# A change to a kernel

A Trainium2 kernel in raw Bass for eight cores. Each change is traced through the code before it is run; then its result is given, and at the end why.

## The inputs

From the reference program:

~~~python
kernel_name = 'mk_prb_d1_jaxref_1024_84a341'
def setup_inputs(seed: int = 0):
    np.random.seed(seed)
    _w = jnp.asarray
    def _L0_attn_setup():
        import jax, jax.numpy as jnp
        import numpy as np
        SCALE = 1024 ** (-0.5)
        key = jax.random.key(seed)
        ks = jax.random.split(key, 5)
        b, s, d = (4, 4096, 1024)
        x = jax.random.normal(ks[0], (b, s, d), dtype=jnp.float32)
        w_std = (2.0 / (d + d)) ** 0.5
        Wq = jax.random.normal(ks[1], (d, d), dtype=jnp.float32) * w_std
        Wk = jax.random.normal(ks[2], (d, d), dtype=jnp.float32) * w_std
        Wv = jax.random.normal(ks[3], (d, d), dtype=jnp.float32) * w_std
        Wr = jax.random.normal(ks[4], (d, d), dtype=jnp.float32) * w_std
        return {'x': x, 'Wq': Wq, 'Wk': Wk, 'Wv': Wv, 'Wr': Wr}
    _L0_attn_in = _L0_attn_setup()
    def _L0_ffn_setup():
        import jax, jax.numpy as jnp
        import numpy as np
        HIDDEN = 1024
        INNER = 4096
        def _weight_quant(w):
            scale = 1.0 / jnp.clip(jnp.mean(jnp.abs(w)), 1e-05)
            wq = jnp.clip(jnp.round(w * scale), -1.0, 1.0) / scale
            return w + jax.lax.stop_gradient(wq - w)
        def _act_quant(x):
            scale = 127.0 / jnp.clip(jnp.max(jnp.abs(x), axis=-1, keepdims=True), 1e-05)
            xq = jnp.clip(jnp.round(x * scale), -128.0, 127.0) / scale
            return x + jax.lax.stop_gradient(xq - x)
        def _bitlinear(x, w):
            return jnp.einsum('bsi,oi->bso', _act_quant(x), _weight_quant(w))
        key = jax.random.key(seed)
        k0, k1, k2, k3 = jax.random.split(key, 4)
        x = jax.random.normal(k0, (4, 2048, HIDDEN), dtype=jnp.float32)
        w_gate = jax.random.normal(k1, (INNER, HIDDEN), dtype=jnp.float32) / np.sqrt(HIDDEN)
        w_up = jax.random.normal(k2, (INNER, HIDDEN), dtype=jnp.float32) / np.sqrt(HIDDEN)
        w_down = jax.random.normal(k3, (HIDDEN, INNER), dtype=jnp.float32) / np.sqrt(INNER)
        return {'x': x, 'w_gate': w_gate, 'w_up': w_up, 'w_down': w_down}
    _L0_ffn_in = _L0_ffn_setup()
    _d = {
        "L0_attn_x": _L0_attn_in["x"],
        "L0_attn_Wq": _L0_attn_in["Wq"],
        "L0_attn_Wk": _L0_attn_in["Wk"],
        "L0_attn_Wv": _L0_attn_in["Wv"],
        "L0_attn_Wr": _L0_attn_in["Wr"],
        "L0_ffn_w_gate": _L0_ffn_in["w_gate"],
        "L0_ffn_w_up": _L0_ffn_in["w_up"],
        "L0_ffn_w_down": _L0_ffn_in["w_down"],
    }
    _x0 = _d["L0_attn_x"]
    _d["L0_attn_x"] = jax.random.normal(jax.random.fold_in(jax.random.key(seed), 1), (16, 2048, 1024), dtype=_x0.dtype)
    del _x0
    return _d
~~~

## The kernel

This version passes the check below. Parts that the changes do not touch are left out, as marked.

~~~python
import numpy as np
import concourse.bass as bass
import concourse.mybir as mybir
from concourse.bass_utils import run_bass_kernel_spmd
from contextlib import ExitStack
F32 = mybir.dt.float32
BF16 = mybir.dt.bfloat16
FP16 = mybir.dt.float16
FP8 = mybir.dt.float8e4
I32 = mybir.dt.int32
I16 = mybir.dt.int16
AF = mybir.ActivationFunctionType
ALU = mybir.AluOpType
AX = mybir.AxisListType
B = 2
S = 2048
D = 1024
I = 4096
TP = 128
NTB = S // TP
NT = B * NTB
NP = NT // 2
ND = 4
FPAIR = ND // 2
SCALE = float(D) ** -0.5
EPS = 1e-5
KB = 1024
NCONST = 4
EVENTS = """iota consts
# ... lines 30 to 44 left out
def build_nc():
    nc = bass.Bass("TRN2", target_bir_lowering=False, dynamic_dma_scratch_size=2048)
    x_h = nc.dram_tensor("x", [NT * TP, D], F32, kind="ExternalInput").ap()
    wq_h = nc.dram_tensor("wq", [D, D], F32, kind="ExternalInput").ap()
    wk_h = nc.dram_tensor("wk", [D, D], F32, kind="ExternalInput").ap()
    wvT_h = nc.dram_tensor("wvT", [D, D], F32, kind="ExternalInput").ap()
    wr_h = nc.dram_tensor("wr", [D, D], F32, kind="ExternalInput").ap()
    wgT_h = nc.dram_tensor("wgT", [D, I], F32, kind="ExternalInput").ap()
    wuT_h = nc.dram_tensor("wuT", [D, I], F32, kind="ExternalInput").ap()
    wdT_h = nc.dram_tensor("wdT", [I, D], F32, kind="ExternalInput").ap()
    y_h = nc.dram_tensor("y", [NT * TP, D], F32, kind="ExternalOutput").ap()
    hq_h = nc.dram_tensor("hq_s", [NT * TP, I], FP16, kind="Internal").ap()
    wd_s = nc.dram_tensor("wd_s", [128, 7 * 16 * 512], FP8, kind="Internal").ap()
    def sb(name, shape, dtype, off_kb):
        return nc.alloc_sbuf_tensor_at(name, shape, dtype, offset=int(off_kb * KB)).ap()
    def cut(ap, n, size):
        return [ap[:, i * size:(i + 1) * size] for i in range(n)]
    ident = sb("ident", [128, 128], BF16, 2.25)
# ... lines 63 to 75 left out
    def column(name, i):
        return sb(name, [128, NT], F32, 4.96875 + 0.125 * i)
    lnv, rstd, qneg, qsum, qrec = [column(n, i) for i, n in enumerate(
        ("lnv", "rstd", "qneg", "qsum", "qrec"))]
    pneg, psum_, prec, xmax, xinv, xsc = [column(n, 5 + i) for i, n in enumerate(
        ("pneg", "psum_", "prec", "xmax", "xinv", "xsc"))]
# ... lines 82 to 86 left out
    wq_sb = sb("wq_sb", [128, 8 * D], BF16, 40.25)
    xn16 = cut(sb("xn16", [128, 2 * D], BF16, 56.25), 2, D)
    xnT = cut(sb("xnT", [128, NT * D], BF16, 72.25), NT, D)
    gT1, gT3, gT2, gnT4 = cut(sb("gT", [128, 4 * 8192], FP8, 72.25), 4, 8192)
    dring = cut(sb("dring", [128, 4 * D], F32, 104.25), 4, D)
    stage = cut(sb("stage", [128, 2 * 4096], FP8, 120.25), 2, 4096)
    wk_sb = [sb("wk0_sb", [128, 8 * D], BF16, 136.25), sb("wk1_sb", [128, 8 * D], BF16, 72.25)]
    key_home = [sb("gk0", [128, D], F32, 136.25), sb("gk1", [128, D], F32, 148.25)]
    wring = cut(sb("wring", [128, 8 * D], F32, 152.25), 8, D)
# ... lines 96 to 98 left out
    gqbc = sb("gqbc", [128, D], F32, 202.25)
    e_sb = sb("e_sb", [128, D], F32, 206.25)
    w2 = cut(sb("w2", [128, 2 * D], BF16, 210.25), 2, D)
    h_sb = cut(sb("h_sb", [128, 2 * I], F32, 136.25), 2, I)
    hq = cut(sb("hq", [128, 4 * D], FP16, 168.25), 4, D)
# ... lines 104 to 113 left out
    vring = cut(sb("vring", [128, 2 * D], F32, 32.25), 2, D)
    wvT_sb = sb("wvT_sb", [128, 8 * D], BF16, 104.25)
    wr_sb = sb("wr_sb", [128, 8 * D], BF16, 120.25)
    wc_sb = [sb("wc0_sb", [128, 8 * D], BF16, 72.25), sb("wc1_sb", [128, 8 * D], BF16, 152.25)]
    jring = [sb("jring%d" % i, [128, D], F32, off) for i, off in enumerate(
        (214.25, 218.25, 168.25, 172.25))]
    jring0 = jring[0:2] + xres[2:4]
    xnr = cut(sb("xnr", [128, 2 * D], BF16, 202.25), 2, D)
    xt = cut(sb("xt", [128, 4 * D], BF16, 206.25), 4, D)
    P01 = nc.alloc_psum_tensor("P01", [128, D], F32).ap()
    P23 = nc.alloc_psum_tensor("P23", [128, D], F32).ap()
    P45 = nc.alloc_psum_tensor("P45", [128, D], F32).ap()
    P6 = nc.alloc_psum_tensor("P6", [128, D], BF16).ap()
    P7 = nc.alloc_psum_tensor("P7", [128, D], BF16).ap()
    P6f, P7f = P6.bitcast(F32), P7.bitcast(F32)
    pair = [P01, P23]
    tbank = [P6, P7]
    def rows(t):
        return slice(t * TP, (t + 1) * TP)
    def half(ap, i):
        return ap[:, i * 512:(i + 1) * 512]
    def blk(ap, k):
        return ap[:, k * 128:(k + 1) * 128]
    def col(ap, t):
        return ap[:, t:t + 1]
    def on_slot(n, t):
        return 16 * (t // n + 1)
    def in_blocks(ap, n):
        return ap.rearrange("p (k r) -> p k r", k=n)
    bank11, bank12, bank21 = half(P01, 0), half(P01, 1), half(P23, 0)
    bankE, bankB = half(P45, 0), P6f
    side = [half(P23, 1), half(P45, 1), P7f]
    def rounded_through(t):
        if t < 2:
            return 0
        if t < 9:
            return t - 1
        if t < 15:
            return 7 + ((t - 8) * 10) // 6
        return 17 + ((t - 14) * 47 + 16) // 17
    def rounds_of(t):
        return range(rounded_through(t - 1), rounded_through(t))
    def rounded(n):
        return (("rndg", "rndu")[n // 32], n % 32)
# ... lines 158 to 172 left out
    PIECES = piece_order()
    POS = {p: i for i, p in enumerate(PIECES)}
    SLOT, BEFORE, USES = [], [], []
# ... lines 176 to 183 left out
    def piece_src(p):
        kind, k = p
        if kind == "wq":
            return wq_h[(k % 8) * 128:(k % 8 + 1) * 128, :]
        if kind == "wk":
            return wk_h[(k % 8) * 128:(k % 8 + 1) * 128, :]
        w = wgT_h if kind in ("absg", "rndg") else wuT_h
        return w[(k % 8) * 128:(k % 8 + 1) * 128, (k // 8) * D:(k // 8 + 1) * D]
    def piece_freed(p):
        kind, k = p
        return {"wq": ("cv_wq", k + 1), "wk": ("cv_wk", k + 1),
                "absg": ("wabs_g", k + 1), "absu": ("wabs_u", k + 1),
                "rndg": ("tern", k + 1), "rndu": ("tern", 32 + k + 1)}[kind]
    def piece_at(p):
        i = POS[p]
        return wring[SLOT[i]], "w_ld%d" % SLOT[i], 16 * USES[i]
    def dpiece(j):
        k = j if j < 32 else (j - 32) // 2 + 16 * (j % 2)
        return wdT_h[k * 128:(k + 1) * 128, :]
    def dpiece_freed(j):
        return ("wabs_d", j + 1) if j < 32 else ("dcap", j - 31)
    VALUE = [("wv", k) for k in range(8)] + [("wr", k) for k in range(8)]
    JOINT = [("wq", k) for k in range(8)] + [("wr", 8 + k) for k in range(8)]
    JOINT += [("wq", 8 + k) for k in range(8)]
    VFIRST = 36
    JPOS = {p: i for i, p in enumerate(JOINT)}
    def joint_src(p):
        kind, k = p
        w = {"wv": wvT_h, "wr": wr_h, "wq": wq_h}[kind]
        return w[(k % 8) * 128:(k % 8 + 1) * 128, :]
    def joint_freed(p):
        kind, k = p
        return {"wv": ("cv_wv", k + 1), "wr": ("cv_wr", k + 1),
                "wq": ("wc%d" % (k // 8), 2 * (k % 8) + 2)}[kind]
    def joint_at(p):
        if p in VALUE:
            i = VALUE.index(p)
            return vring[i % 2], "v_ld%d" % (i % 2), 16 * (i // 2 + 1)
        i = JPOS[p]
        return (jring0 if i < 8 else jring)[i % 4], "j_ld%d" % (i % 4), 16 * (i // 4 + 1)
    def quad(p, c):
        return [(2 * p, c), (2 * p + 1, c + 4), (2 * p + 1, c), (2 * p, c + 4)]
# ... lines 226 to 229 left out
    HI = {key: i + 1 for i, key in enumerate(chunks)}
    NUP = len(chunks) - 8 * ND
    def quantised_beside(p, c):
        first = 2 * p - 1 if p == FPAIR else 2 * p - 2
        return [(t, c) for t in range(first, 2 * p)]
# ... lines 235 to 238 left out
    QI = {key: i for i, key in enumerate(pieces)}
    def stored(t):
        return [("hq_st%d" % (QI[(t, c)] % 4), 16 * (QI[(t, c)] // 4 + 1)) for c in range(4)]
    def parts_of(p):
        return [("E", 2 * p + 1, 1), ("E", 2 * p + 1, 0), ("P", 2 * p, 0), ("P", 2 * p + 1, 1),
                ("P", 2 * p + 1, 0), ("P", 2 * p, 1)]
    def mixes_of(p):
        return [("M", 2 * p + j // 2, j % 2) for j in range(4)]
# ... lines 247 to 250 left out
    YA = {key: i + 1 for i, key in enumerate(added)}
    EARLIER, last_of = {}, {}
    for kind, t, i in added:
        EARLIER[(kind, t, i)] = last_of.get((t, i), 0)
        last_of[(t, i)] = YA[(kind, t, i)]
    def halves(ap, n):
        return ap.rearrange("p (a n) -> p a n", a=2)[:, :, n * 512:(n + 1) * 512]
    def xpart(p, i):
        return xset[p % 2][:, i * 512:(i + 1) * 512]
    def hpart(p, i):
        home = (hrow[p % 2] + [hsum[p % 2]])[i // 2]
        return home[:, (i % 2) * 2048:(i % 2 + 1) * 2048]
    with ExitStack() as stack:
        M = {n: stack.enter_context(nc.semaphore(n)) for n in EVENTS}
# ... lines 265 to 267 left out
            def pieces_through(p):
                while pos[0] <= POS[p]:
                    i = pos[0]
                    if BEFORE[i] >= 0:
                        name, value = piece_freed(PIECES[BEFORE[i]])
                        e.wait_ge(M[name], value)
                    e.dma_start(out=wring[SLOT[i]], in_=piece_src(PIECES[i])).then_inc(
                        M["w_ld%d" % SLOT[i]], 16)
                    pos[0] += 1
            def x_again(t):
                if t >= 4:
                    e.wait_ge(M["xv"], t - 3)
                elif t == 0:
                    e.wait_ge(M["xn16"], NT)
                e.dma_start(out=xring[t % 4], in_=x_h[rows(t), :]).then_inc(
                    M["xq_ld%d" % (t % 4)], 16)
            def turn_xi(t):
                p = t // 2
                e.wait_ge(M["xi"], t + 1)
                if t in (2, 3):
                    e.wait_ge(M["k_sum"], NT)
                elif 4 <= t < 8:
                    e.wait_ge(M["gu"], 16 * (p - 1))
                elif t >= 8:
                    e.wait_ge(M["up"], 16 * (p - 1 - FPAIR))
                out = xset[p % 2][:, (t % 2) * D:(t % 2 + 1) * D]
                e.dma_start_transpose(out=in_blocks(out, 8), in_=xi[t % 2]).then_inc(
                    M["xiT%d" % (t % 2)], 16)
            def down_piece(j):
                if j >= 4:
                    name, value = dpiece_freed(j - 4)
                    e.wait_ge(M[name], value)
                elif j == 0:
                    e.wait_ge(M["k"], 24)
                e.dma_start(out=dring[j % 4], in_=dpiece(j)).then_inc(M["d_ld%d" % (j % 4)], 16)
            def hq_store(t, c):
                n = QI[(t, c)]
                e.wait_ge(M["hq"], n + 1)
                e.dma_start(out=halves(hq_h[rows(t), :], c), in_=in_blocks(hq[n % 4], 2)).then_inc(
                    M["hq_st%d" % (n % 4)], 16)
            def wd_store(k):
                e.wait_ge(M["dT"], 4 * (k + 1))
                out = wd_s.rearrange("p (b k n) -> p b k n", b=7, k=16)[:, :, k, :]
                e.dma_start(out=out, in_=in_blocks(stage[k % 2][:, 0:7 * 512], 7)).then_inc(
                    M["wd_st%d" % (k % 2)], 16)
            def wd_load(b):
                e.dma_start(out=wdb[b][:], in_=wd_s[:, b * 8192:(b + 1) * 8192]).then_inc(
                    M["wd_ld%d" % b], 16)
# ... lines 316 to 329 left out
            def x_rest(t):
                if t >= 4:
                    e.wait_ge(M["y_st%d" % (t % 4)], on_slot(4, t - 4))
                elif t == 0:
                    e.wait_ge(M["up"], NUP)
                elif t == 2:
                    e.wait_ge(M["wc0"], 16)
                e.dma_start(out=xres[t % 4], in_=x_h[rows(t), :]).then_inc(
                    M["xr_ld%d" % (t % 4)], 16)
            def value_load(i):
                if i >= 2:
                    name, value = joint_freed(VALUE[i - 2])
                    e.wait_ge(M[name], value)
                elif i == 0:
                    e.wait_ge(M["gu"], 8 * ND)
                    e.wait_ge(M["gT"], 16)
                e.dma_start(out=vring[i % 2], in_=joint_src(VALUE[i])).then_inc(
                    M["v_ld%d" % (i % 2)], 16)
            def turn_xn(t):
                e.wait_ge(M["xnr"], t + 1)
                if t >= 4:
                    e.wait_ge(M["mix"], 2 * (t - 3))
                elif t == 0:
                    e.wait_ge(M["up"], NUP)
                e.dma_start_transpose(out=in_blocks(xt[t % 4], 8), in_=xnr[t % 2]).then_inc(
                    M["xt_ld%d" % (t % 4)], 16)
# ... lines 356 to 441 left out
        def vector_prog(e):
# ... lines 443 to 447 left out
            def moments(t):
                xb = xring[t % 4]
                e.wait_ge(M["x_ld%d" % (t % 4)], on_slot(4, t))
                for i in range(2):
                    e.bn_stats(bnst[t % 2][:, 6 * i:6 * i + 6], half(xb, i)).then_inc(M["bn"], 1)
                e.wait_ge(M["bn"], 2 * t + 2)
                e.bn_aggr(mv[:, 2 * t:2 * t + 2], bnst[t % 2]).then_inc(M["mv"], 1)
            def normalise(t):
                e.wait_ge(M["rstd"], t + 1)
                if t >= 2:
                    e.wait_ge(M["tn"], t - 1)
                e.tensor_scalar(xn16[t % 2], xring[t % 4], col(mv, 2 * t), col(rstd, t),
                                ALU.subtract, ALU.mult).then_inc(M["xn16"], 1)
            def query_in(k):
                slot, sem, value = piece_at(("wq", k))
                e.wait_ge(M[sem], value)
                e.tensor_scalar_mul(wq_sb[:, k * D:(k + 1) * D], slot, SCALE).then_inc(M["cv_wq"], 1)
            def query_max(t):
                e.wait_ge(M["q"], t + 1)
                e.reduce_max(col(qneg, t), pair[t % 2][:], axis=AX.X,
                             negate=True).then_inc(M["q_max"], 1)
            def query_weighted(t):
                e.wait_ge(M["q_exp"], t + 1)
                e.reciprocal(col(qrec, t), col(qsum, t)).then_inc(M["q_rec"], 1)
                e.wait_ge(M["q_rec"], t + 1)
                if t >= 2:
                    e.wait_ge(M["q_sum"], t - 1)
                e.scalar_tensor_tensor(w2[t % 2], pair[t % 2][:], col(qrec, t), e_sb[:],
                                       ALU.mult, ALU.mult).then_inc(M["q_w2"], 1)
            def key_max(t):
                e.wait_ge(M["k"], t + 1)
                e.reduce_max(col(pneg, t), pair[t % 2][:], axis=AX.X,
                             negate=True).then_inc(M["p_max"], 1)
            def key_weighted(t):
                e.wait_ge(M["p_exp"], t + 1)
                e.reciprocal(col(prec, t), col(psum_, t)).then_inc(M["p_rec"], 1)
                e.wait_ge(M["p_rec"], t + 1)
                if t >= 2:
                    e.wait_ge(M["k_sum"], t - 1)
                else:
                    e.wait_ge(M["q_sum"], NT)
                e.scalar_tensor_tensor(w2[t % 2], pair[t % 2][:], col(prec, t), e_sb[:],
                                       ALU.mult, ALU.mult).then_inc(M["p_w2"], 1)
            def weight_sum(i):
                e.wait_ge(M[("wabs_g", "wabs_u", "wabs_d")[i]], 32)
                e.reduce_sum(col(wred, i), wsum[:, 32 * i:32 * i + 32],
                             axis=AX.X).then_inc(M["ws_red"], 1)
            def weight_mean(i):
                e.wait_ge(M["ws_mm"], i + 1)
                e.tensor_scalar(col(wmean, i), P7f[:, 0:1], 1.0 / (I * D), 1e-5, ALU.mult,
                                ALU.max).then_inc(M["ws_mean"], 1)
                e.wait_ge(M["ws_mean"], i + 1)
                e.reciprocal(col(winv, i), col(wmean, i)).then_inc(M["ws_inv"], 1)
            def ternary(n):
                kind, k = rounded(n)
                slot, _, _ = piece_at((kind, k))
                kk, cq = k % 8, k // 8
                if kind == "rndg":
                    b = ((0, 3), (1, 2))[kk // 4][cq // 2]
                    c = b * 8192 + (kk % 4) * 2048 + (cq % 2) * D
                    home = wg8[:, c:c + D]
                else:
                    home = wu8[:, kk * I + cq * D:kk * I + (cq + 1) * D]
                    if k == 0:
                        e.wait_ge(M["cv_wk"], 16)
                e.wait_ge(M["t_round"], n + 1)
                e.tensor_scalar(home, slot.bitcast(I32), 1.0, -1.0, ALU.min, ALU.max,
                                saturate=False).then_inc(M["tern"], 1)
            def key_total(b):
                e.wait_ge(M["gk_mm"], b + 1)
                e.tensor_scalar_mul(gkcol[:, 8 * b:8 * b + 8], P6f[:, 0:8],
                                    1.0 / SCALE).then_inc(M["gk_col"], 1)
                e.wait_ge(M["gk_col"], b + 1)
            def rows_normal(t):
                e.wait_ge(M["xq_ld%d" % (t % 4)], on_slot(4, t))
                e.tensor_scalar(xring[t % 4], xring[t % 4], col(mv, 2 * t), col(rstd, t),
                                ALU.subtract, ALU.mult).then_inc(M["xn"], 1)
            def rows_max(t):
                e.wait_ge(M["xn"], t + 1)
                e.reduce_max(col(xmax, t), xring[t % 4], axis=AX.X,
                             apply_absolute_value=True).then_inc(M["xm"], 1)
            def rows_scale(t):
                e.wait_ge(M["xm"], t + 1)
                e.tensor_scalar(col(xinv, t), col(xmax, t), 1e-5, 1.0 / 127.0, ALU.max,
                                ALU.mult).then_inc(M["xinv"], 1)
                e.wait_ge(M["xinv"], t + 1)
                e.reciprocal(col(xsc, t), col(xinv, t)).then_inc(M["xs"], 1)
                e.tensor_scalar_mul(cgu[:, 2 * t:2 * t + 2], wmean[:, 0:2],
                                    col(xinv, t)).then_inc(M["cgu"], 1)
            def rows_whole(t):
                e.wait_ge(M["xv"], t + 1)
                e.tensor_copy(xi[t % 2], xi[t % 2].bitcast(I16)).then_inc(M["xi"], 1)
            def row_sums(p):
                a11, a12, a21, a22, s1, s2, s3, s4 = [xpart(p, i) for i in range(8)]
                n = 4 * (p - FPAIR)
                for i in range(2):
                    e.wait_ge(M["xiT%d" % i], on_slot(2, 2 * p + i))
                e.tensor_tensor(s1, a21, a22, ALU.add).then_inc(M["xS"], 1)
                e.tensor_tensor(s3, a11, a21, ALU.subtract).then_inc(M["xS"], 1)
                e.wait_ge(M["xS"], n + 1)
                e.tensor_tensor(s2, s1, a11, ALU.subtract).then_inc(M["xS"], 1)
                e.wait_ge(M["xS"], n + 3)
                e.tensor_tensor(s4, a12, s2, ALU.subtract).then_inc(M["xS"], 1)
            def gate_block(n):
# ... lines 552 to 558 left out
                if i == 0:
                    e.tensor_tensor(t1, b12, b11, ALU.subtract,
                                    saturate=False).then_inc(M["gT"], 1)
                elif i == 1:
                    e.tensor_tensor(t3, b22, b12, ALU.subtract,
                                    saturate=False).then_inc(M["gT"], 1)
                elif i == 2:
                    e.wait_ge(M["gT"], 4 * k + 1)
                    e.tensor_tensor(t2, b22, t1, ALU.subtract,
                                    saturate=False).then_inc(M["gT"], 1)
                else:
                    e.wait_ge(M["gT"], 4 * k + 3)
                    e.tensor_tensor(nt4, b21, t2, ALU.subtract,
# ... lines 572 to 585 left out
                if t + 3 < NT:
                    normalise(t + 3)
                if t + 4 < NT:
                    moments(t + 4)
                query_weighted(t)
            weight_sum(0)
            done = [0]
            def ternaries(count):
                for n in range(done[0], count):
                    ternary(n)
                done[0] = max(done[0], count)
            for t in range(NT):
                key_max(t)
                if t == 1:
                    weight_mean(0)
                if t == 11:
                    weight_mean(1)
                ternaries(rounded_through(t - 1))
                key_weighted(t)
                ternaries(rounded_through(t) - 1)
                if t == 10:
                    weight_sum(1)
                if t == 19:
                    key_total(0)
                if t in (24, 27):
                    rows_normal((t - 24) // 3)
                if t in (25, 28):
                    rows_max((t - 25) // 3)
                    rows_scale((t - 25) // 3)
                if t in (26, 29):
                    rows_whole((t - 26) // 3)
            ternaries(64)
            def hidden(t, jj, bank, g):
                n = HI[(t, jj)]
                e.wait_ge(M["g"], n)
                if t >= ND:
                    e.wait_ge(M["up"], n - 8 * ND)
                if t >= 2:
                    e.wait_ge(M["hv"], QI[(t - 2, jj % 4)] + 1)
                e.scalar_tensor_tensor(h_sb[t % 2][:, jj * 512:(jj + 1) * 512], bank,
                                       col(cgu, 2 * t + 1), g, ALU.mult,
                                       ALU.mult).then_inc(M["h"], 1)
            def hidden_max(t, c):
                e.wait_ge(M["h"], max(HI[(t, c)], HI[(t, c + 4)]))
                i = 4 * (t % 2) + c
                e.tensor_reduce(hm8[:, i:i + 1], halves(h_sb[t % 2], c), axis=AX.XY, op=ALU.max,
                                apply_absolute_value=True).then_inc(M["hm"], 1)
            def hidden_scale(t):
                i = 4 * (t % 2)
                e.wait_ge(M["hm"], 4 * (t + 1) if t < ND else 8 * (t // 2) + 8)
                e.reduce_max(col(hmax, t), hm8[:, i:i + 4], axis=AX.X).then_inc(M["hx"], 1)
                e.wait_ge(M["hx"], t + 1)
                e.tensor_scalar(col(hinv, t), col(hmax, t), 1e-5, 1.0 / 127.0, ALU.max,
                                ALU.mult).then_inc(M["hinv"], 1)
                e.wait_ge(M["hinv"], t + 1)
                e.reciprocal(col(hsc, t), col(hinv, t)).then_inc(M["hs"], 1)
            def hidden_whole(t, c):
                n = QI[(t, c)]
                e.wait_ge(M["hv"], n + 1)
                e.tensor_copy(hq[n % 4], hq[n % 4].bitcast(I16)).then_inc(M["hq"], 1)
            for t in range(ND):
                for jj in range(8):
                    n = 8 * t + jj
                    hidden(t, jj, half(P23, jj % 2), g_sb[jj % 2])
                    if n == 1:
                        key_total(1)
                    if t and 1 <= jj < 5:
                        hidden_whole(t - 1, jj - 1)
# ... lines 654 to 669 left out
            def down_cap(i):
                k, r = i // 2, i % 2
                e.wait_ge(M["d_round"], i + 1)
                if k >= 2 and r == 0:
                    e.wait_ge(M["wd_st%d" % (k % 2)], 16 * (k // 2))
                out = stage[k % 2].rearrange("p (b n) -> p b n", b=8)
                out = out[:, 3:7:3, :] if r else out[:, 0:8:7, :]
                e.tensor_scalar(out, in_blocks(dring[i % 4].bitcast(I32), 2), 1.0, -1.0, ALU.min,
                                ALU.max, saturate=False).then_inc(M["dcap"], 1)
            def gate_sum(p, c, event, bank, product, slot):
                n = 4 * (p - FPAIR) + c + 1
                e.wait_ge(M["gE"], n)
                e.wait_ge(M[product], n)
                e.tensor_tensor(g_sb[slot], bank, ge[:], ALU.add).then_inc(M[event], 1)
            for p in range(FPAIR, NP):
                t0, t1 = 2 * p, 2 * p + 1
# ... lines 686 to 726 left out
            def hidden_sums(p):
                a11, a12, a21, a22, s1, s2 = [hpart(p, i) for i in range(6)]
                for i in range(2):
                    e.wait_ge(M["hqT%d" % (2 * (p % 2) + i)], on_slot(2, p))
                if p == 0:
                    e.wait_ge(M["h"], len(chunks))
                e.tensor_tensor(s1, a21, a22, ALU.add).then_inc(M["dS"], 1)
                e.wait_ge(M["dS"], 3 * p + 1)
                e.tensor_tensor(a21, a11, a21, ALU.subtract).then_inc(M["dS"], 1)
                e.tensor_tensor(s2, s1, a11, ALU.subtract).then_inc(M["dS"], 1)
            def hidden_sum4(p):
                e.wait_ge(M["dP1"], p + 1)
                e.wait_ge(M["dS"], 3 * p + 3)
                e.tensor_tensor(hpart(p, 0), hpart(p, 1), hpart(p, 5),
                                ALU.subtract).then_inc(M["dS4"], 1)
            def rows_again(t):
                e.wait_ge(M["xr_ld%d" % (t % 4)], on_slot(4, t))
                if t >= 2:
                    e.wait_ge(M["xt_ld%d" % ((t - 2) % 4)], on_slot(4, t - 2))
                else:
                    e.wait_ge(M["xiT%d" % t], on_slot(2, NT - 2 + t))
                e.tensor_scalar(xnr[t % 2], xres[t % 4], col(mv, 2 * t), col(rstd, t),
                                ALU.subtract, ALU.mult).then_inc(M["xnr"], 1)
                e.tensor_scalar_mul(col(cdv, t), col(hinv, t), wmean[:, 2:3]).then_inc(M["cd"], 1)
            def add_part(key, bank, event, p):
                kind, t, i = key
                e.wait_ge(M[event], p + 1)
                e.wait_ge(M["cd"], t + 1)
                e.wait_ge(M["xnr"], t + 1)
                if EARLIER[key]:
                    e.wait_ge(M["ya"], EARLIER[key])
                xr = half(xres[t % 4], i)
                e.scalar_tensor_tensor(xr, bank, col(cdv, t), xr, ALU.mult,
                                       ALU.add).then_inc(M["ya"], 1)
            def add_mix(t, i):
                n = 2 * t + i
                e.wait_ge(M["mix"], n + 1)
                if EARLIER[("M", t, i)]:
                    e.wait_ge(M["ya"], EARLIER[("M", t, i)])
                xr = half(xres[t % 4], i)
                e.tensor_tensor(xr, xr, side[n % 3], ALU.add).then_inc(M["ya"], 1)
            def joint_out(b, m):
                slot, sem, value = joint_at(("wq", 8 * b + m))
                e.wait_ge(M[sem], value)
                for i in range(2):
                    e.wait_ge(M["wp%d" % b], 2 * m + i + 1)
                    e.tensor_tensor(half(wc_sb[b][:, m * D:(m + 1) * D], i), half(slot, i),
                                    side[i], ALU.add).then_inc(M["wc%d" % b], 1)
# ... lines 775 to 810 left out
        def scalar_prog(e):
            e.preload_act_table_set("natural_log_exp_and_others")
            last_abs = [None]
            def x_load(t):
                if t >= 4:
                    e.wait_ge(M["xn16"], t - 3)
                e.dma_start(out=xring[t % 4], in_=x_h[rows(t), :]).then_inc(
                    M["x_ld%d" % (t % 4)], 16)
            def inv_std(t):
                e.wait_ge(M["mv"], t + 1)
                e.activation(col(lnv, t), col(mv, 2 * t + 1), AF.Ln,
                             bias=epsv[:, 0:1]).then_inc(M["ln"], 1)
                e.wait_ge(M["ln"], t + 1)
                e.activation(col(rstd, t), col(lnv, t), AF.Exp, scale=-0.5).then_inc(M["rstd"], 1)
            def rows_out(t):
                e.wait_ge(M["tn"], t + 1)
                e.copy(xnT[t], tbank[t % 2][:]).then_inc(M["xnT"], 1)
            def query_exp(t):
                e.wait_ge(M["q_max"], t + 1)
                if t >= 1:
                    e.wait_ge(M["q_w2"], t)
                e.activation(e_sb[:], pair[t % 2][:], AF.Exp, bias=col(qneg, t),
                             accum_out=col(qsum, t)).then_inc(M["q_exp"], 1)
            def key_exp(t):
                e.wait_ge(M["p_max"], t + 1)
                if t >= 1:
                    e.wait_ge(M["p_w2"], t)
                else:
                    e.wait_ge(M["q_w2"], NT)
                e.activation(e_sb[:], pair[t % 2][:], AF.Exp, bias=col(pneg, t),
                             accum_out=col(psum_, t)).then_inc(M["p_exp"], 1)
            def query_total(b):
                e.wait_ge(M["q_sum"], NTB * (b + 1))
                if b:
                    e.wait_ge(M["cv_wk"], 8)
                e.copy(gqbc[:], P45[:]).then_inc(M["gq"], 1)
            def key_row(b):
                e.wait_ge(M["k_sum"], NTB * (b + 1))
                e.copy(key_home[b][0:1, :], P45[0:1, :]).then_inc(M["gk_row"], 1)
            def sum_abs(kind, n):
                name = ("wabs_g", "wabs_u", "wabs_d")[kind]
                if kind < 2:
                    slot, sem, value = piece_at((("absg", "absu")[kind], n))
                else:
                    slot, sem, value = dring[n % 4], "d_ld%d" % (n % 4), 16 * (n // 4 + 1)
                e.wait_ge(M[sem], value)
                if last_abs[0]:
                    e.wait_ge(M[last_abs[0][0]], last_abs[0][1])
                e.activation(junk[:], slot, AF.Abs,
                             accum_out=col(wsum, 32 * kind + n)).then_inc(M[name], 1)
                last_abs[0] = (name, n + 1)
            def round_piece(n):
                slot, sem, value = piece_at(rounded(n))
                e.wait_ge(M["ws_inv"], n // 32 + 1)
                e.wait_ge(M[sem], value)
                e.activation(slot.bitcast(I32), slot, AF.Copy,
                             scale=col(winv, n // 32)).then_inc(M["t_round"], 1)
            def rows_up(t):
                e.wait_ge(M["xs"], t + 1)
                if t >= 2:
                    e.wait_ge(M["xiT%d" % (t % 2)], on_slot(2, t - 2))
                elif t == 0:
                    e.wait_ge(M["cv_wk"], 16)
                e.activation(xi[t % 2].bitcast(I16), xring[t % 4], AF.Copy,
                             scale=col(xsc, t)).then_inc(M["xv"], 1)
# ... lines 876 to 891 left out
                if t + 2 < NT:
                    rows_out(t + 2)
                if t + 7 < NT:
                    x_load(t + 7)
                if t + 4 < NT:
                    inv_std(t + 4)
                sum_abs(0, t)
                if 3 <= t < 31 and t % 2 == 1:
                    sum_abs(1, (t - 3) // 2)
            for t in range(NT):
                if t == 1:
                    query_total(1)
                if t == 17:
                    key_row(0)
                key_exp(t)
                if t < 9:
                    sum_abs(1, 14 + 2 * t)
                    sum_abs(1, 15 + 2 * t)
                for n in rounds_of(t):
                    round_piece(n)
                if t in (25, 28):
                    rows_up((t - 25) // 3)
            key_row(1)
            def silu(t, jj, source, g, scale):
                n = HI[(t, jj)]
                e.activation(g, source, AF.Silu, scale=scale).then_inc(M["g"], 1)
            def gate_direct(t, jj):
                n = HI[(t, jj)]
                e.wait_ge(M["gu"], n)
                if n > 2:
                    e.wait_ge(M["h"], n - 2)
                silu(t, jj, half(P01, jj % 2), g_sb[jj % 2], col(cgu, 2 * t))
            def hidden_up(t, c):
                n = QI[(t, c)]
                e.wait_ge(M["hs"], t + 1)
                if n >= 4:
                    e.wait_ge(M["hq_st%d" % (n % 4)], 16 * (n // 4))
                e.activation(in_blocks(hq[n % 4].bitcast(I16), 2), halves(h_sb[t % 2], c), AF.Copy,
                             scale=col(hsc, t)).then_inc(M["hv"], 1)
            def down_round(i):
                j = 32 + i
                e.wait_ge(M["ws_inv"], 3)
                e.wait_ge(M["d_ld%d" % (j % 4)], 16 * (j // 4 + 1))
                e.activation(dring[j % 4].bitcast(I32), dring[j % 4], AF.Copy,
                             scale=col(winv, 2)).then_inc(M["d_round"], 1)
# ... lines 937 to 961 left out
            def value_in(k):
                slot, sem, value = joint_at(("wv", k))
                e.wait_ge(M[sem], value)
                if k == 0:
                    e.wait_ge(M["wd_st0"], 16 * 8)
                    e.wait_ge(M["wd_st1"], 16 * 8)
                e.copy(wvT_sb[:, k * D:(k + 1) * D], slot[:]).then_inc(M["cv_wv"], 1)
            def value_out(n):
                k = n % 8
                slot, sem, value = joint_at(("wr", n))
                e.wait_ge(M[sem], value)
                if n == 0:
                    e.wait_ge(M["gk_col"], 2)
                if n == 8:
                    e.wait_ge(M["wp0"], 16)
                e.activation(wr_sb[:, k * D:(k + 1) * D], slot[:], AF.Copy,
                             scale=col(gkcol, n)).then_inc(M["cv_wr"], 1)
            def moved(product, n, out, bank, event):
                e.wait_ge(M[product], n + 1)
                e.copy(out, bank).then_inc(M[event], 1)
            for p in range(FPAIR, NP):
                t0, t1 = 2 * p, 2 * p + 1
# ... lines 984 to 1024 left out
            def y_store(t):
                e.wait_ge(M["ya"], max(last_of[(t, 0)], last_of[(t, 1)]))
                e.dma_start(out=y_h[rows(t), :], in_=xres[t % 4]).then_inc(
                    M["y_st%d" % (t % 4)], 16)
# ... lines 1029 to 1059 left out
            y_store(NT - 1)
        def tensor_prog(e):
            e.wait_ge(M["consts"], NCONST)
            def turned(bank, of, event):
                for k in range(8):
                    inst = e.transpose(blk(bank, k), blk(of, k), ident[:])
                inst.then_inc(M[event], 1)
            def turn_rows(t):
                e.wait_ge(M["xn16"], t + 1)
                if t >= 2:
                    e.wait_ge(M["xnT"], t - 1)
                turned(tbank[t % 2], xn16[t % 2], "tn")
            def project(t, w, event):
                for k in range(8):
                    if event == "q" and t == 0:
                        e.wait_ge(M["cv_wq"], k + 1)
                    for i in range(2):
                        c = k * D + i * 512
                        inst = e.matmul(half(pair[t % 2], i), blk(xnT[t], k), w[:, c:c + 512],
                                        start=(k == 0), stop=(k == 7))
                inst.then_inc(M[event], 1)
            def query(t):
                e.wait_ge(M["xnT"], t + 1)
                if t >= 2:
                    e.wait_ge(M["q_w2"], t - 1)
                project(t, wq_sb, "q")
            def key(t):
                e.wait_ge(M["p_w2"] if t >= 2 else M["q_w2"], t - 1 if t >= 2 else NT - 1 + t)
                if t % NTB == 0:
                    e.wait_ge(M["cv_wk"], 8 * (t // NTB + 1))
                project(t, wk_sb[t // NTB], "k")
            def total(t, event):
                for i in range(2):
                    inst = e.matmul(half(P45, i), ones_b[:], half(w2[t % 2], i),
                                    start=(t % NTB == 0), stop=(t % NTB == NTB - 1))
                inst.then_inc(M[event], 1)
            def query_sum(t):
                e.wait_ge(M["q_w2"], t + 1)
                if t == NTB:
                    e.wait_ge(M["gq"], 1)
                total(t, "q_sum")
            def key_sum(t):
                e.wait_ge(M["p_w2"], t + 1)
                if t == 0:
                    e.wait_ge(M["gq"], 2)
                if t == NTB:
                    e.wait_ge(M["gk_row"], 1)
                total(t, "k_sum")
            def weight_total(i):
                e.wait_ge(M["ws_red"], i + 1)
                e.matmul(P7f[:, 0:1], ones_f[:], col(wred, i), start=True,
                         stop=True).then_inc(M["ws_mm"], 1)
            def key_column(b):
                e.wait_ge(M["gk_row"], b + 1)
                for k in range(8):
                    inst = e.matmul(P6f[:, k:k + 1], blk(key_home[b], k)[0:1, :], ones_f[0:1, 0:1],
                                    start=True, stop=True)
                inst.then_inc(M["gk_mm"], 1)
            turn_rows(0)
            turn_rows(1)
            for t in range(NT):
                query(t)
                if t + 2 < NT:
                    turn_rows(t + 2)
                if t:
                    query_sum(t - 1)
            for t in range(NT):
                key(t)
                if t == 0:
                    query_sum(NT - 1)
                else:
                    key_sum(t - 1)
                if t in (1, 11):
                    weight_total(t // 10)
                if t == 18:
                    key_column(0)
            key_sum(NT - 1)
            def gate_up(t, jj):
                n = 8 * t + jj
                b = jj // 4
                if jj == 0:
                    e.wait_ge(M["xiT%d" % (t % 2)], on_slot(2, t))
                if t == 0 and jj % 2 == 0:
                    e.wait_ge(M["tern"], 40 + 4 * jj)
                if n >= 2:
                    e.wait_ge(M["g"], n - 1)
                    e.wait_ge(M["h"], n - 1)
                rows_of = xset[(t // 2) % 2][:, (t % 2) * D:(t % 2 + 1) * D]
                for k in range(8):
                    g = ((gB11, gB12), (gB21, gB22))[k // 4][b]
                    c = (k % 4) * 2048 + (jj % 4) * 512
                    e.matmul(half(P01, jj % 2), blk(rows_of, k), g[:, c:c + 512],
                             start=(k == 0), stop=(k == 7))
                    c = k * I + jj * 512
                    inst = e.matmul(half(P23, jj % 2), blk(rows_of, k), wu8[:, c:c + 512],
                                    start=(k == 0), stop=(k == 7))
                inst.then_inc(M["gu"], 1)
            for t in range(ND):
                for jj in range(8):
                    gate_up(t, jj)
                    if t == 0 and jj == 0:
                        key_column(1)
            weight_total(2)
            def gate_part(p, c, event, part, w, bank, seeded):
                for k in range(4):
                    inst = e.matmul(bank, blk(xpart(p, part), k),
                                    w[:, k * 2048 + c * 512:k * 2048 + (c + 1) * 512],
                                    start=(k == 0 and not seeded), stop=(k == 3),
                                    skip_group_check=True)
                inst.then_inc(M[event], 1)
            def up(t, jj, n):
                if n >= 3:
                    e.wait_ge(M["h"], 8 * ND + n - 2)
                elif n == 0:
                    e.wait_ge(M["h"], 8 * ND)
                elif n == 1:
                    e.wait_ge(M["gk_row"], 2)
                else:
                    e.wait_ge(M["ws_mean"], 3)
                rows_of = xset[(t // 2) % 2][:, (t % 2) * D:(t % 2 + 1) * D]
                for k in range(8):
                    inst = e.matmul(side[n % 3], blk(rows_of, k),
                                    wu8[:, k * I + jj * 512:k * I + (jj + 1) * 512],
                                    start=(k == 0), stop=(k == 7))
                inst.then_inc(M["up"], 1)
            for p in range(FPAIR, NP):
                for c in range(4):
# ... lines 1187 to 1193 left out
                    else:
                        e.wait_ge(M["gk_col"], 2)
                        e.wait_ge(M["gk_row"], 2)
                        e.wait_ge(M["gT"], 16)
# ... lines 1198 to 1214 left out
                    up(*fourth, 4 * n + 3)
            def down_part(p, event, part, b, bank, seeded):
                if p == 0:
                    e.wait_ge(M["wd_ld%d" % b], 16)
                for k in range(16):
                    inst = e.matmul(bank, blk(hpart(p, part), k), half(wdb[b], k),
                                    start=(k == 0 and not seeded), stop=(k == 15),
                                    skip_group_check=True)
                inst.then_inc(M[event], 1)
            def joint(b):
                e.wait_ge(M["cv_wv"], 8)
                e.wait_ge(M["cv_wr"], 8 * (b + 1))
                for m in range(8):
                    for i in range(2):
# ... lines 1229 to 1234 left out
                        for k in range(8):
                            c = k * D + i * 512
                            inst = e.matmul(side[i],
                                            wvT_sb[:, k * D + m * 128:k * D + (m + 1) * 128],
                                            wr_sb[:, c:c + 512], start=(k == 0), stop=(k == 7))
                        inst.then_inc(M["wp%d" % b], 1)
            def mix(t, i):
                n = 2 * t + i
# ... lines 1243 to 1252 left out
                for k in range(8):
                    c = k * D + i * 512
                    inst = e.matmul(side[n % 3], blk(xt[t % 4], k), wc_sb[b][:, c:c + 512],
                                    start=(k == 0), stop=(k == 7))
                inst.then_inc(M["mix"], 1)
            joint(0)
            for p in range(NP):
# ... lines 1260 to 1293 left out
_NC_CACHE = []
# ... lines 1295 to 1318 left out
~~~

## The check

Each version is built for the chip and then run in the instruction-level simulator with its race detector on. The run must end, and the outputs must be finite and agree with the reference within bounds. A version can fail by a data race, a semaphore race, a deadlock, NaN or inf, wrong values, a read of memory that it has not written, or a refusal by the build. The simulator fills memory that was never written with NaN and refuses most reads of bytes that still belong to an earlier tile.

## Change 1, to the kernel above

~~~diff
--- before.py
+++ after.py
@@ -123,11 +123,11 @@
     P01 = nc.alloc_psum_tensor("P01", [128, D], F32).ap()
     P23 = nc.alloc_psum_tensor("P23", [128, D], F32).ap()
     P45 = nc.alloc_psum_tensor("P45", [128, D], F32).ap()
-    P6 = nc.alloc_psum_tensor("P6", [128, D], BF16).ap()
-    P7 = nc.alloc_psum_tensor("P7", [128, D], BF16).ap()
-    P6f, P7f = P6.bitcast(F32), P7.bitcast(F32)
+    P67 = nc.alloc_psum_tensor("P67", [128, D], F32).ap()
+    P6f, P7f = P67[:, 0:512], P67[:, 512:D]
     pair = [P01, P23]
-    tbank = [P6, P7]
+    three = [P01, P23, P67]
+    tbank = [P6f.bitcast(BF16), P7f.bitcast(BF16)]
     def rows(t):
         return slice(t * TP, (t + 1) * TP)
     def half(ap, i):
@@ -476,7 +476,7 @@
                                        ALU.mult, ALU.mult).then_inc(M["q_w2"], 1)
             def key_max(t):
                 e.wait_ge(M["k"], t + 1)
-                e.reduce_max(col(pneg, t), pair[t % 2][:], axis=AX.X,
+                e.reduce_max(col(pneg, t), three[t % 3][:], axis=AX.X,
                              negate=True).then_inc(M["p_max"], 1)
             def key_weighted(t):
                 e.wait_ge(M["p_exp"], t + 1)
@@ -486,7 +486,7 @@
                     e.wait_ge(M["k_sum"], t - 1)
                 else:
                     e.wait_ge(M["q_sum"], NT)
-                e.scalar_tensor_tensor(w2[t % 2], pair[t % 2][:], col(prec, t), e_sb[:],
+                e.scalar_tensor_tensor(w2[t % 2], three[t % 3][:], col(prec, t), e_sb[:],
                                        ALU.mult, ALU.mult).then_inc(M["p_w2"], 1)
             def weight_sum(i):
                 e.wait_ge(M[("wabs_g", "wabs_u", "wabs_d")[i]], 32)
@@ -595,18 +595,16 @@
                     ternary(n)
                 done[0] = max(done[0], count)
             for t in range(NT):
+                if t == 10:
+                    weight_mean(1)
                 key_max(t)
-                if t == 1:
+                if t == 0:
                     weight_mean(0)
-                if t == 11:
-                    weight_mean(1)
                 ternaries(rounded_through(t - 1))
                 key_weighted(t)
                 ternaries(rounded_through(t) - 1)
-                if t == 10:
+                if t == 8:
                     weight_sum(1)
-                if t == 19:
-                    key_total(0)
                 if t in (24, 27):
                     rows_normal((t - 24) // 3)
                 if t in (25, 28):
@@ -615,6 +613,7 @@
                 if t in (26, 29):
                     rows_whole((t - 26) // 3)
             ternaries(64)
+            key_total(0)
             def hidden(t, jj, bank, g):
                 n = HI[(t, jj)]
                 e.wait_ge(M["g"], n)
@@ -837,7 +836,7 @@
                     e.wait_ge(M["p_w2"], t)
                 else:
                     e.wait_ge(M["q_w2"], NT)
-                e.activation(e_sb[:], pair[t % 2][:], AF.Exp, bias=col(pneg, t),
+                e.activation(e_sb[:], three[t % 3][:], AF.Exp, bias=col(pneg, t),
                              accum_out=col(psum_, t)).then_inc(M["p_exp"], 1)
             def query_total(b):
                 e.wait_ge(M["q_sum"], NTB * (b + 1))
@@ -901,9 +900,9 @@
             for t in range(NT):
                 if t == 1:
                     query_total(1)
+                key_exp(t)
                 if t == 17:
                     key_row(0)
-                key_exp(t)
                 if t < 9:
                     sum_abs(1, 14 + 2 * t)
                     sum_abs(1, 15 + 2 * t)
@@ -1069,25 +1068,33 @@
                 if t >= 2:
                     e.wait_ge(M["xnT"], t - 1)
                 turned(tbank[t % 2], xn16[t % 2], "tn")
-            def project(t, w, event):
+            def project(t, w, event, out):
                 for k in range(8):
                     if event == "q" and t == 0:
                         e.wait_ge(M["cv_wq"], k + 1)
                     for i in range(2):
                         c = k * D + i * 512
-                        inst = e.matmul(half(pair[t % 2], i), blk(xnT[t], k), w[:, c:c + 512],
+                        inst = e.matmul(half(out, i), blk(xnT[t], k), w[:, c:c + 512],
                                         start=(k == 0), stop=(k == 7))
                 inst.then_inc(M[event], 1)
             def query(t):
                 e.wait_ge(M["xnT"], t + 1)
                 if t >= 2:
                     e.wait_ge(M["q_w2"], t - 1)
-                project(t, wq_sb, "q")
+                project(t, wq_sb, "q", pair[t % 2])
             def key(t):
-                e.wait_ge(M["p_w2"] if t >= 2 else M["q_w2"], t - 1 if t >= 2 else NT - 1 + t)
+                if t >= 3:
+                    e.wait_ge(M["p_w2"], t - 2)
+                elif t == 2:
+                    e.wait_ge(M["xnT"], NT)
+                    e.wait_ge(M["ws_mean"], 1)
+                else:
+                    e.wait_ge(M["q_w2"], NT - 1 + t)
+                if t == 11:
+                    e.wait_ge(M["ws_mean"], 2)
                 if t % NTB == 0:
                     e.wait_ge(M["cv_wk"], 8 * (t // NTB + 1))
-                project(t, wk_sb[t // NTB], "k")
+                project(t, wk_sb[t // NTB], "k", three[t % 3])
             def total(t, event):
                 for i in range(2):
                     inst = e.matmul(half(P45, i), ones_b[:], half(w2[t % 2], i),
@@ -1111,6 +1118,8 @@
                          stop=True).then_inc(M["ws_mm"], 1)
             def key_column(b):
                 e.wait_ge(M["gk_row"], b + 1)
+                if b:
+                    e.wait_ge(M["gk_col"], 1)
                 for k in range(8):
                     inst = e.matmul(P6f[:, k:k + 1], blk(key_home[b], k)[0:1, :], ones_f[0:1, 0:1],
                                     start=True, stop=True)
@@ -1127,13 +1136,16 @@
                 key(t)
                 if t == 0:
                     query_sum(NT - 1)
-                else:
-                    key_sum(t - 1)
-                if t in (1, 11):
-                    weight_total(t // 10)
-                if t == 18:
-                    key_column(0)
+                    e.wait_ge(M["xnT"], NT)
+                    weight_total(0)
+                if t == 10:
+                    e.wait_ge(M["p_w2"], 9)
+                    weight_total(1)
+                if t >= 2:
+                    key_sum(t - 2)
+            key_sum(NT - 2)
             key_sum(NT - 1)
+            key_column(0)
             def gate_up(t, jj):
                 n = 8 * t + jj
                 b = jj // 4
~~~

### Trace

1. The diff, in order.
- PSUM: P6 and P7 (BF16, 2 KiB each) become P67, [128, 1024] F32; P6f and P7f are its halves, tbank their BF16 bitcasts, `three = [P01, P23, P67]`.
- Vector `key_max`, `key_weighted`: the bank becomes `three[t % 3]`.
- Vector key loop: `weight_mean(1)` opens t=10, `weight_mean(0)` moves to t=0, `weight_sum(1)` to t=8, `key_total(0)` after `ternaries(64)`.
- Scalar: `key_exp` reads `three[t % 3]`; `key_row(0)` follows `key_exp(17)`.
- Tensor: `project` takes `out`; `key` gets new waits; `key_column(1)` waits on gk_col 1; `weight_total` moves to t=0 and t=10, `key_sum` lags by two, `key_column(0)` follows the loop.

2. Space and legality. P01, P23, P45 and P67 are 4 KiB per partition each: 16 KiB, all eight banks, as before. P67[:, 0:512] is 2048 bytes, one bank; as BF16 it is 1024 columns, the eight 128-column blocks that `turned` writes. Each `half(out, i)` is 512 F32, one bank. The Trainium skill's PSUM page limits a matmul output to one bank, which holds. `key_max` and `key_weighted` take one PSUM tensor each. No printed line still uses P6 or P7 by name.

3. Reuse of P67 after the transposes. Does anything still read tbank when the new writers arrive? `weight_total(0)` follows `e.wait_ge(M["xnT"], NT)`, and xnT 32 means every `rows_out` copy is complete. `key(2)` repeats that wait and adds ws_mean 1, incremented by the `tensor_scalar` that reads P7f. Both old readers are covered.

4. First trips on the three banks. key(0) writes P01 after q_w2 31; query 30 was its last user, and `query_weighted(30)` gives 31. key(1) writes P23 after q_w2 32. key(2) writes P67. key(3) returns to P01 after p_w2 1, which follows key_max(0), key_exp(0) and key_weighted(0). In general key(t) waits for p_w2 t-2, the last reader of block t-3, which held the same bank.

5. Does the early `weight_total(0)` block anything? Tensor at t=0 has issued key(0) and query_sum(31), then waits for ws_red 1. Vector gives it in `weight_sum(0)`, before its key loop, after wabs_g 32 from scalar's query loop. Nothing printed there needs key(1). Vector then does key_max(0) (k 1) and weight_mean(0) (ws_mm 1), and only afterwards key_weighted(0). key(2) gets ws_mean 1. No cycle.

6. The lag of key_sum against w2. key_weighted(t) waits for k_sum t-1, which means key_sum(t-2) has read w2[t%2]. Tensor issues key_sum(t-2) in trip t, after key(t). At t=2: key_sum(0) needs p_w2 1 and gq 2; scalar's `query_total(1)` runs after key_exp(0), on q_sum 32 and cv_wk 8. Then key_weighted(2) gets k_sum 1. At t=9: key_weighted(9) needs k_sum 8, from key_sum(7) in trip 9. After the loop key_sum(30) and key_sum(31) complete the 32. No slot is overwritten early and no wait lacks its increment.

7. Middle trip, the weight mean at t=10. Scalar finishes absu at t=8 (14 pieces in the query loop, then 14+2t and 15+2t: 30 and 31 at t=8). Can vector starve that by waiting for wabs_u 32 at the end of t=8? A load may wait for a "tern". Through t=8 scalar rounds 7 pieces, the seventh after absu 31; vector has by then done `ternaries(rounded_through(8) - 1)` = 6, every one that scalar's earlier rounding permits. So no ternary held behind `weight_sum(1)` can be needed to load absu 31. The body of `piece_order` is left out, but this bound comes from scalar's order alone.

8. Tensor in trip 10: key(10) needs p_w2 8 and writes P23; then p_w2 9 clears P67 of block 8; ws_red 2 comes from vector t=8, after p_w2 9. weight_total(1) writes P7f. Vector at t=9 needs k 10, t_round 7, p_exp 10 and k_sum 8, all earlier. At t=10 weight_mean(1) reads P7f on ws_mm 2 before key_max(10). key(11), which overwrites P67, waits for p_w2 9 and ws_mean 2. key_weighted(10) needs k_sum 9 from key_sum(8), issued after weight_total(1). Both the bank and the chain are closed.

9. The batch boundary at t=17. key_exp(17) needs p_w2 17; key_weighted(16) needs k_sum 15, from key_sum(14) in trip 16. key_row(0) then needs k_sum 16: key_sum(15), trip 17, on p_w2 16. In trip 18 key_sum(16) restarts P45 with `start=True` after gk_row 1, so the row copy is complete first. key_row(0) overwrites part of wk0_sb, whose last reader, key(15), precedes key_sum(15) on the tensor queue; the TensorE page has matmuls complete in program order.

10. key_home[0] must now survive to the end of the loop. It starts at 136.25 KiB. Of the printed tensors placed there, wk0_sb was finished at block 15, key_home[1] lies at 148.25, and h_sb starts at 136.25. The first h_sb write is `hidden(0, 0)`, on vector after `key_total(0)`, which waits for gk_mm 1, so the matmuls have read the row. Some placements are left out, and printed lines show no other writer.

11. key_column(0) writes P6f after key_sum(31), hence after p_w2 32; block 29, P67's last user, is read out. key_column(1) rewrites the same eight columns and now waits for gk_col 1, the increment of the vector read. It sits after gate_up(0, 0). Does that stall tern 64? Vector reaches key_total(0) after 64 ternaries; their rounding lies in scalar's key loop, before `gate_direct`. gate_up(0, 0) itself needs tern 40 and the first transpose. The printed sync waits on gu start at 16, so gate_up(0, 1) cannot be needed. The wait is met.

12. End of loop: gate_up(0, 0) writes P01 and P23, last used by blocks 30 and 31; p_w2 32 was waited for in key_sum(31). weight_total(2) and `bankB` come later on P67: by printed lines weight_total(2) waits for ws_red 3, gk_col 2 guards `bankB`, and ws_mean 3 guards the next write of P7f, in `up`. All new waits are thresholds on counters that one engine raises in order, so no other increment can meet them.

13. Weighing. No race, cycle or changed value was found; the arithmetic is the same in other banks. The riskiest new access is key(11) writing P67 over the weight mean's column, closed by `e.wait_ge(M["ws_mean"], 2)`; next is the late read of key_home[0], closed by key_total(0) before `hidden(0, 0)`. The remaining doubt is in left-out placements and the piece order. The forecast is a pass.

Verdict before the run: it passes the check (chance of passing: 84 in 100).

### Result

The version passed the check. It also gave the right result on a Trainium2 chip.

## Why change 1 passed

A near version failed with a data race:

~~~text
PsumBankConflict: PSUM bank conflict (core 0): DVE READ(P67) and the earlier PE WRITE(P67) both use PSUM bank 6, partitions 0-31, and nothing orders them: the earlier instruction is PE instruction #1436 and engine DVE is only synchronized with PE instructions through #1418.
Prior Instruction I-10627 :  PE Matmult out=[dt.float32@P67_set+1:[[1024, 128], [1, 1]]] in=[dt.float32@ones_f_45_set:[[128, 1], [1, 1]], dt.float32@gk1_83_set+128:[[1024, 1], [1, 128]]] start_tensor_calc=True stop_tensor_calc=True tile_size=(32, 128) tile_position=(0, 0) 
[cut]
~~~

From that version to this one:

~~~diff
--- before.py
+++ after.py
@@ -1119,4 +1119,6 @@
             def key_column(b):
                 e.wait_ge(M["gk_row"], b + 1)
+                if b:
+                    e.wait_ge(M["gk_col"], 1)
                 for k in range(8):
                     inst = e.matmul(P6f[:, k:k + 1], blk(key_home[b], k)[0:1, :], ones_f[0:1, 0:1],
~~~

The weak point is the reuse of P67's first eight columns. `key_column(0)` fills them after the key loop, vector reads them in `key_total(0)`, and `key_column(1)` refills them after `gate_up(0, 0)`.

In the kernel before the change, `key_total(0)` ran at t=19, where `rounded_through(19)` is 31. The later `e.wait_ge(M["tern"], 40 + 4 * jj)` (40 at jj=0) and `key_sum(31)`'s p_w2 32 therefore implied that the read was done. With `key_total(0)` after `ternaries(64)`, neither implies it.

`if b: e.wait_ge(M["gk_col"], 1)` restores the order, because the vector read itself raises gk_col.

The near version lacks only those two lines. Its message names a PE write of P67 column 1 from gk1 at +128, which is k=1 of `key_column(1)`, against a DVE read of P67, which is `key_total(0)`: `key_total(1)` waits for gk_mm 2, raised after this write. DVE is ordered only through #1418; the 16 matmuls of `gate_up(0, 0)` plus k=0 and k=1 lead to #1436, so #1418 is `key_column(0)`'s last matmul, the one that raises gk_mm 1. The count from the start agrees: 512 query, 256 transpose, 64 query-sum, 512 key, 64 key-sum, 2 weight-total and 8 `key_column(0)` instructions make 1418.

The deciding rule comes from the message and the PSUM page: two engines on one bank and quadrant need an order. The other new waits hold: from t=3 on `key(t)` waits for p_w2 t-2, the last read of the block that held its bank, and `key(2)` and `key(11)` wait for ws_mean 1 and 2, which cover the weight means' column in P67.

The trace in hindsight. The forecast was right. Step 11 decided it: it names the rewrite of the same eight columns and the gk_col 1 wait, which the near version's race shows to be necessary. Its numbers stand on recount: block 29 is the last on P67, and 64 roundings lie in scalar's key loop.

Step 13 ranked `key(11)` as riskiest; the near version's message concerns the step 11 site. Steps 7, 10 and 12 touch left-out lines: the piece order, other placements, and the unprinted waits around `bankB`. The passing run settles those doubts for the simulator. The separate chip run gave the right result.

To carry over. When a read of a PSUM bank is moved later on its engine, check each later writer of that bank for a wait that the read itself raises, because a wait on another counter may have covered it only through the old position.
